# A change to a kernel

A Trainium2 kernel in raw Bass. Each change is traced through the code before it is run; then its result is given, and at the end why.

## The inputs

The reference program's inputs, by name, type and shape:

~~~text
x: float32 [8, 256, 512]
ctx_2048: float32 [8, 256, 512]
L0_xattn_ssm_kernel: float32 [32, 512]
L0_xattn_D: float32 [32]
L0_ffn_gate_up_packed: int32 [2816, 64]
L0_ffn_gate_up_scales: float16 [4, 2816]
L0_ffn_down_packed: int32 [512, 176]
L0_ffn_down_scales: float16 [11, 512]
~~~

## The kernel

This version passes the check below. Parts that the changes do not touch are left out, as marked.

~~~python
from contextlib import ExitStack
import concourse.bass as bass
from concourse import mybir
F32 = mybir.dt.float32
F16 = mybir.dt.float16
I32 = mybir.dt.int32
ALU = mybir.AluOpType
ACT = mybir.ActivationFunctionType
AX = mybir.AxisListType
RMAX = bass.bass_isa.ReduceOp.max
P = 128
EXPONENT = 0x7F800000
TINY = 1e-30
TAP_BITS = 13
CTX_BITS = 6
XLN_BITS = 11
W_BITS = 11
CODE_BITS = 14
H_BITS = 10
LN_EPS = 1e-5
RMS_EPS = 1e-6
def over(ap, *dims):
    return bass.AP(ap.tensor, ap.offset, [ap.ap[0], *dims])
class Chain:
    def __init__(self, eng, sem):
        self.eng, self.sem, self.base, self.n = eng, sem, 0, 0
# ... lines 27 to 30 left out
    def enter(self, turn, per_turn):
        self.start, self.per = self.n, per_turn
        self.base, self.n = turn * per_turn + self.start, 0
    def leave(self, turns):
        assert self.n == self.per, (self.n, self.per)
        self.base, self.n = 0, self.start + turns * self.per
def xattn_ffn(nc, x, ctx, ssm_kernel, D, gate_up_packed, gate_up_scales, down_packed, down_scales, out):
    B, HD, L = x.shape
    H = ssm_kernel.shape[0]
    CH = HD // H
    GROUPS = 4
    HG = H // GROUPS
    TOK = HG * CH * B
    NT = TOK // P
    LB = L // P
    HC = CH * B
    ROWS = 12
    HW = ROWS * B
    NP_ = 4 * HC + HC // 2
    I = gate_up_packed.shape[0] // 2
    IT = I // P
    OT = 2 * IT
    PAD = P + L
    WG = gate_up_packed.shape[1]
    WD = down_packed.shape[1]
    assert TOK == 512 and CH == 8 and B == 8 and LB == 4 and NT == 4
    x_t = x.rearrange("b (t r) l -> t r b l", r=P // B)
    ctx_t = ctx.rearrange("b (t r) l -> t r b l", r=P // B)
    out_t = out.rearrange("b (t r) l -> t r b l", r=P // B)
    with ExitStack() as stack:
        def sb(name, shape, dt):
            return stack.enter_context(nc.sbuf_tensor(name, shape, dt))
        def sem(name):
            return stack.enter_context(nc.semaphore(name))
        xt = sb("xt", [P, 2, NT, L], F32)
# ... lines 66 to 70 left out
        prod = sb("prod", [P, LB * NP_], F32)
        kv = sb("kv", [P, 2, 2, LB * NP_], F16)
# ... lines 73 to 77 left out
        wgu = sb("wgu", [P, 2, LB, 2 * I], F16)
        wd = sb("wd", [P, 2, IT, L], F16)
        hT = sb("hT", [P, IT, 2, TOK], F16)
        sg = sb("sg", [P, 2, TOK], F32)
        junk = sb("junk", [P, L], mybir.dt.bfloat16)
        ident = sb("ident", [P, P], F32)
        identh = sb("identh", [P, P], F16)
# ... lines 85 to 88 left out
        sc = sb("sc", [P, 4 * OT + 4 * IT], F32)
# ... lines 90 to 95 left out
        taps = aT[0:H, 0, :]
        pads = aT[0:H, 1:4, :].rearrange("p a l -> p (a l)").bitcast(F16)[:, 0:2 * PAD] \
            .rearrange("p (s n) -> p s n", s=2)
        CHUNK = 4 * L
        stage = hT[:, :, :, :].rearrange("p a b t -> p (a b t)")
        codes = stage[:, 0:CHUNK]
        whole = stage[:, CHUNK:3 * CHUNK].bitcast(F32)
        w_hi = stage[:, 3 * CHUNK:4 * CHUNK]
        w_lo = stage[:, 4 * CHUNK:5 * CHUNK]
        early = xlT[:, :, :, :].rearrange("p a b t -> p (a b t)").bitcast(I32)
        packed_gu = early[:, 0:OT * WG].rearrange("p (t w) -> p t w", t=OT)
        signs = early[:, OT * WG:OT * WG + CHUNK // 8]
        packed_d = sg[:, :, :].rearrange("p a t -> p (a t)").bitcast(I32)[:, 0:4 * WD] \
            .rearrange("p (t w) -> p t w", t=4)
        scale_rows = sb("scale_rows", [P, 2, P], F16)
        gs_rows = scale_rows[0:4 * OT, 0, :]
        ds_rows = scale_rows[0:4 * IT, 1, :]
        psA = stack.enter_context(nc.psum_tensor("psA", [P, 4, 512], F32))
        psF = stack.enter_context(nc.psum_tensor("psF", [P, 4, 512], F32))
        toe_dram = nc.dram_tensor("toe_scratch", [H, 2 * PAD], F16, kind="Internal").ap()
        pow_dram = nc.dram_tensor("pow_scratch", [H], F32, kind="Internal").ap()
        taps_in = sem("taps_in")
        scales_in = sem("scales_in")
        gu_in = sem("gu_in")
        down_in = sem("down_in")
        x_in = sem("x_in")
# ... lines 122 to 124 left out
        stored = sem("stored")
# ... lines 126 to 131 left out
        scales_ready = sem("scales_ready")
        codes_ready = sem("codes_ready")
        whole_ready = sem("whole_ready")
        whi_ready = sem("whi_ready")
        wlo_ready = sem("wlo_ready")
        w_turned = sem("w_turned")
        bank_left = sem("bank_left")
# ... lines 139 to 141 left out
        ctx_placed = sem("ctx_placed")
# ... lines 143 to 145 left out
        kv_hi = sem("kv_hi")
        kv_lo = sem("kv_lo")
        conv_done = sem("conv_done")
# ... lines 149 to 162 left out
        h_lo = sem("h_lo")
        y_done = sem("y_done")
        y_squared = sem("y_squared")
        result_ready = sem("result_ready")
        dve_link = sem("dve_link")
        pool_link = sem("pool_link")
        chunks = [(False, t, min(4, OT - t)) for t in range(0, OT, 4)] + [(True, t, 1) for t in range(4)]
        NCH = len(chunks)
        def placed_before(c):
            return sum(6 if d else 2 * LB for d, _, _ in chunks[:c])
        def turned_before(c):
            return sum(3 if d else LB for d, _, _ in chunks[:c])
        def place(eng, copy, c, first):
            down, t0, nt = chunks[c]
            for k in range(first, 3 if down else LB, 2):
                eng.wait_ge(w_turned, turned_before(c) + k + 1)
                bank = psF[:, k, :].bitcast(F16)
                for part in range(2):
                    if down:
                        b0, nb = 4 * k, min(4, IT - 4 * k)
                        src = bank[:, part * 512:part * 512 + nb * P].rearrange("p (b o) -> p b o", o=P)
                        dst = wd[:, part, b0:b0 + nb, t0 * P:(t0 + 1) * P]
                    else:
                        src = bank[:, part * 512:part * 512 + nt * P].rearrange("p (w e j) -> p w j e", j=4, e=2)
                        dst = wgu[:, part, k, t0 * P:(t0 + nt) * P].rearrange("p (w j e) -> p w j e", j=4, e=2)
                    copy(dst, src).then_inc(bank_left, 1)
        block = stack.enter_context(nc.Block())
        @block.sync
        def _(sp):
            sp.dma_start(taps, ssm_kernel).then_inc(taps_in, 16)
            sp.dma_start(cst[0:H, 0:1], D.rearrange("(h a) -> h a", a=1)).then_inc(taps_in, 16)
            def load(dst, src, g, s):
                for t in range(NT):
                    sp.dma_start(dst[:, t, :], src[bass.ds(g * NT + t, 1)].rearrange("o r b l -> (o r) b l"))\
                        .then_inc(s, 16)
            load(ct, ctx_t, 0, ctx_in)
            sp.dma_start(packed_gu, gate_up_packed.rearrange("(t o) w -> o t w", o=P)).then_inc(gu_in, 16)
            sp.dma_start(gs_rows, gate_up_scales.rearrange("g (t o) -> (g t) o", o=P)).then_inc(scales_in, 16)
            sp.dma_start(ds_rows, down_scales.rearrange("g (t o) -> (g t) o", o=P)).then_inc(scales_in, 16)
            load(xt[:, 0], x_t, 0, x_in)
            sp.wait_ge(taps_ready, 1)
            sp.dma_start(toe_dram, pads.rearrange("p s n -> p (s n)")).then_inc(stored, 16)
            sp.dma_start(pow_dram.rearrange("(h a) -> h a", a=1), cst[0:H, 3:4]).then_inc(stored, 16)
            sp.wait_ge(stored, 32)
            sp.dma_start(kcol[:, :], bass.AP(pow_dram.tensor, 0, [[0, P], [1, H]])).then_inc(pow_in, 16)
            def load_toeplitz(n, par):
                row = toe_dram[bass.ds(n, 1)]
                sp.dma_start(toe[:, par], bass.AP(row.tensor, row.offset + 1, [[1, P], [PAD, 2], [1, L]]))\
                    .then_inc(toe_in[par], 16)
            for s in range(HG):
                if s >= 2:
                    sp.wait_ge(conv_done, s - 1)
                load_toeplitz(s, s % 2)
                if s == 0:
                    sp.dma_start(packed_d, down_packed.rearrange("(t o) w -> o t w", o=P)).then_inc(down_in, 16)
            with sp.Fori(0, GROUPS - 1) as g:
                sp.wait_ge(stored, 64 * g + 32)
                slot = (g + 1) % 2
                for t in range(NT):
                    sp.dma_start(xt[:, bass.ds(slot, 1), t, :].rearrange("p a l -> p (a l)"),
                                 x_t[bass.ds((g + 1) * NT + t, 1)].rearrange("o r b l -> (o r) b l")).then_inc(x_in, 16)
                sp.wait_ge(xl_turned, 4 * g + 4)
                load(ct, ctx_t, g + 1, ctx_in)
                for s in range(HG):
                    sp.wait_ge(conv_done, 8 * g + 7 + s)
                    load_toeplitz(8 * g + 8 + s, s % 2)
        @block.gpsimd
        def _(pool):
            nc.gpsimd.memset(aT[0:H, 1:4, :], 0.0).then_inc(zeroed, 1)
            nc.gpsimd.memset(ident[:, :], 0.0).then_inc(pool_link, 1)
            nc.gpsimd.memset(identh[:, :], 0.0).then_inc(pool_link, 1)
            pool.wait_ge(pool_link, 2)
            for m in (ident, identh):
                nc.gpsimd.affine_select(out=m[:, :], in_=m[:, :], compare_op=ALU.not_equal, fill=1.0, base=0,
                                        pattern=[[-1, P]], channel_multiplier=1).then_inc(ident_made, 1)
            nc.gpsimd.memset(z[:, :, :, :], 0.0).then_inc(zeroed, 1)
            pool.wait_ge(scale_max, 1)
            nc.gpsimd.partition_all_reduce(cst[:, 6:8], cst[:, 4:6], P, RMAX).then_inc(scale_all, 1)
            def head(n, s):
                if not isinstance(n, int) or n:
                    pool.wait_ge(kv_lo, n)
                k = kT[:, 0, s, 0:HC]
                nc.gpsimd.tensor_tensor(
                    over(prod[:, 0:1], [NP_, LB], [HC, 4], [1, HC]), over(k, [HG * HW, LB], [0, 4], [1, HC]),
                    over(k, [HG * HW, LB], [B, 4], [1, HC]), ALU.mult)
                nc.gpsimd.tensor_tensor(
                    over(prod[:, 4 * HC:4 * HC + 1], [NP_, LB], [1, HC // 2]), over(k, [HG * HW, LB], [1, HC // 2]),
                    over(kT[:, 0, s, HC // 2:HC], [HG * HW, LB], [1, HC // 2]), ALU.mult).then_inc(prod_done, 1)
            def chunk(c):
                down, t0, nt = chunks[c]
                if c == 0:
                    pool.wait_ge(scales_ready, 1)
                pool.wait_ge(codes_ready, c + 1)
                if c:
                    pool.wait_ge(wlo_ready, c)
                if down:
                    n = IT * P
                    w, v = whole[:, 0:n].rearrange("p (g k) -> p g k", k=P), codes[:, 0:n].rearrange("p (g k) -> p g k", k=P)
                    s_ = over(sc[:, 4 * OT + t0:4 * OT + t0 + 1], [4, IT], [0, P])
                else:
                    n = nt * L
                    w = whole[:, 0:n].rearrange("p (t g k) -> p t g k", g=4, k=P)
                    v = codes[:, 0:n].rearrange("p (t g k) -> p t g k", g=4, k=P)
                    s_ = over(sc[:, t0:t0 + 1], [1, nt], [OT, 4], [0, P])
                nc.gpsimd.tensor_tensor(w, v, s_, ALU.mult).then_inc(whole_ready, 1)
                pool.wait_ge(whi_ready, c + 1)
                if c:
                    pool.wait_ge(w_turned, turned_before(c))
                nc.gpsimd.tensor_tensor(w_lo[:, 0:n], whole[:, 0:n], w_hi[:, 0:n], ALU.subtract).then_inc(wlo_ready, 1)
            pool.wait_ge(ctx_placed, 4)
            for c in range(NCH):
                if c < HG:
                    head(c, c)
                chunk(c)
            with pool.Fori(0, GROUPS - 1) as g:
                pool.wait_ge(ctx_placed, 4 * g + 8)
                for s in range(HG):
                    head(8 * g + 8 + s, s)
        @block.vector
        def _(dve):
            link = Chain(dve, dve_link)
            V = nc.vector
            def col(i):
                return small[:, i, :]
# ... lines 287 to 330 left out
            def prep_x(G, slot_x):
                dve.wait_ge(x_in, 64 * G + 64)
                V.tensor_scalar(col(3), col(1), 2.0 ** -CTX_BITS, None, ALU.mult)
                for t in range(NT):
                    last = V.bn_stats(stats[:, t, :], slot_x(t))
                link(last)
                moments()
                link(V.tensor_tensor(col(5), col(5), col(1), ALU.mult))
                kg = kc[:, G:G + 1, :] if isinstance(G, int) else kc[:, bass.ds(G, 1), :]
                link(V.tensor_tensor(col(5), col(5), kg.rearrange("p a t -> p (a t)"), ALU.mult))
                for t in range(NT):
                    last = V.tensor_scalar(qn[:, t, :], slot_x(t), col(12)[:, t:t + 1], col(5)[:, t:t + 1],
                                           ALU.subtract, ALU.mult)
                last.then_inc(q_scaled, 1)
            def split_low(n, par):
                dve.wait_ge(kv_hi, n + 1)
                V.tensor_tensor(kv[:, par, 1, :], prod[:, :], kv[:, par, 0, :], ALU.subtract).then_inc(kv_lo, 1)
            def attend(n, s, G):
                dve.wait_ge(conv_done, n + 1)
                if s == 0:
                    dve.wait_ge(q_placed, 4 * G + 4)
                yv, q = psA[:, 0, 0:1], qT[:, 0, s, 0:1]
                qd = qT[:, 0, s, B:B + 1]
                QS, ZS = HG * HW, 8 * HW
# ... lines 355 to 360 left out
                V.tensor_tensor(over(z[:, 0, 7, HC // 2:HC], [ZS, LB], [HC // 2, 2], [1, HC // 2]),
                                over(psA[:, 0, 4 * HC:4 * HC + 1], [512, LB], [0, 2], [1, HC // 2]),
                                over(q, [QS, LB], [HC // 2, 2], [1, HC // 2]), ALU.mult).then_inc(conv_used, 1)
                dve.wait_ge(conv_used, n + 1)
                z8, tail = z[:, :, :, 0:HC], z[:, :, :, HC:HW]
                link(V.tensor_tensor(z8[:, :, 0:4], z8[:, :, 0:4], z8[:, :, 4:8], ALU.add))
                link(V.tensor_tensor(ze[:, :, :, :], tail[:, :, 4:6], tail[:, :, 6:8], ALU.add))
# ... lines 368 to 373 left out
            def post(G, slot_x):
                for t in range(NT):
                    dve.wait_ge(back_turned, 4 * G + t + 1)
                    if t:
                        dve.wait_ge(x2_ready, 4 * G + t)
                    V.scalar_tensor_tensor(slot_x(t), psA[:, t, :], col(3)[:, t:t + 1], slot_x(t),
                                           ALU.mult, ALU.add).then_inc(x2_ready, 1)
                    if t:
                        V.bn_stats(stats[:, t - 1, :], slot_x(t - 1))
                dve.wait_ge(x2_ready, 4 * G + 4)
                V.memset(col(14), 0.0)
                link(V.bn_stats(stats[:, NT - 1, :], slot_x(NT - 1)))
                moments()
                link(V.tensor_scalar(col(5), col(5), 2.0 ** XLN_BITS, None, ALU.mult))
                for t in range(NT):
                    V.tensor_scalar(xf[:, t, :].rearrange("p (w j e) -> p w j e", j=4, e=2),
                                    slot_x(t).rearrange("p (w e j) -> p w j e", j=4, e=2),
                                    col(12)[:, t:t + 1], col(5)[:, t:t + 1],
                                    ALU.subtract, ALU.mult).then_inc(xf_ready, 1)
                for t in range(NT):
                    dve.wait_ge(xh_ready, 4 * G + t + 1)
                    V.tensor_tensor(xl[:, t, :], xf[:, t, :], xh[:, t, :], ALU.subtract).then_inc(xl_ready, 1)
            def scales():
# ... lines 397 to 406 left out
                V.tensor_scalar(sc[:, 4 * OT:], sc[:, 4 * OT:], cst[:, 11:12], big, ALU.mult, ALU.mult)\
                    .then_inc(scales_ready, 1)
                link(V.tensor_scalar(cst[:, 12:13], cst[:, 8:9], 2.0 ** -(XLN_BITS + W_BITS), None, ALU.mult))
                link(V.tensor_scalar(cst[:, 13:14], cst[:, 10:11], 2.0 ** -(XLN_BITS + W_BITS + H_BITS), None, ALU.mult))
# ... lines 411 to 413 left out
                link(V.tensor_tensor(cst[:, 15:16], cst[:, 14:15], cst[:, 14:15], ALU.mult))
                link(V.tensor_scalar(cst[:, 15:16], cst[:, 15:16], RMS_EPS, TINY ** -1, ALU.mult, ALU.min))
            def unpack(c):
                down, t0, nt = chunks[c]
                if c == 0:
                    dve.wait_ge(gu_in, 16)
                if down:
                    dve.wait_ge(down_in, 16)
                if c:
                    dve.wait_ge(whole_ready, c)
                src = packed_d[:, t0, :] if down else \
                    packed_gu[:, t0:t0 + nt, :].rearrange("p t w -> p (t w)")
                words = WD if down else nt * WG
                c32 = codes[:, 0:8 * words].bitcast(I32).rearrange("p (w j) -> p j w", j=4)
                for j in range(4):
                    shift = 9 - 4 * j
                    op = ALU.logical_shift_left if shift > 0 else ALU.logical_shift_right
                    V.tensor_scalar(c32[:, j, :], src, abs(shift), 0x0E000E00, op, ALU.bitwise_and)
                    link(V.tensor_scalar(signs[:, 0:words], src, 12 - 4 * j, -0x7FFF8000,
                                         ALU.logical_shift_left, ALU.bitwise_and))
                    last = V.tensor_tensor(c32[:, j, :], c32[:, j, :], signs[:, 0:words], ALU.bitwise_or)
                    if j < 3:
                        link(last)
                last.then_inc(codes_ready, 1)
            def pair(N, p):
                par = p % 2
                dve.wait_ge(up_done, N + 1)
                dve.wait_ge(silu_done, N + 1)
                V.scalar_tensor_tensor(sg[:, par, :], psF[:, 2 * par + 1, :], cst[:, 13:14], sg[:, par, :],
                                       ALU.mult, ALU.mult).then_inc(h_ready, 1)
                dve.wait_ge(h_hi, N + 1)
                V.tensor_tensor(hT[:, p, 1, :], sg[:, par, :], hT[:, p, 0, :], ALU.subtract).then_inc(h_lo, 1)
            def finish(g, slot_x):
                dve.wait_ge(y_squared, 4 * g + 4)
                link(V.tensor_scalar(col(8), ss[:, :], 1.0 / L, cst[:, 15:16], ALU.mult, ALU.add))
                rsqrt(col(8), col(9), col(10), col(11))
                for t in range(NT):
                    V.scalar_tensor_tensor(slot_x(t), y[:, t, :], col(9)[:, t:t + 1], slot_x(t),
                                           ALU.mult, ALU.add).then_inc(result_ready, 1)
            def first_slot(t):
                return xt[:, 0, t, :]
            prep_ctx(0)
            dve.wait_ge(pow_in, 16)
            for e in range(2):
                rows = slice(64 * e, 64 * e + 64)
                last = V.tensor_copy(kc[rows, :, :].rearrange("p a t -> p (a t)"), kcol[rows, e::2])
            link(last)
            prep_x(0, first_slot)
            scales()
            dve.wait_ge(zeroed, 2)
            split_low(0, 0)
            for c in range(NCH):
                if c < HG:
                    attend(c, c, 0)
                unpack(c)
                if c + 1 < HG:
                    split_low(c + 1, (c + 1) % 2)
                if c:
                    place(dve, V.tensor_copy, c - 1, 1)
            post(0, first_slot)
            place(dve, V.tensor_copy, NCH - 1, 1)
            with dve.Fori(0, GROUPS - 1) as g:
                link.enter(g, LINKS)
                def this_slot(t):
                    return xt[:, bass.ds(g % 2, 1), t, :].rearrange("p a l -> p (a l)")
                def next_slot(t):
                    return xt[:, bass.ds((g + 1) % 2, 1), t, :].rearrange("p a l -> p (a l)")
                prep_ctx(g + 1)
                pair(11 * g, 0)
                prep_x(g + 1, next_slot)
                pair(11 * g + 1, 1)
                split_low(8 * g + 8, 0)
                pair(11 * g + 2, 2)
                for s in range(HG):
                    if s + 1 < HG:
                        split_low(8 * g + 9 + s, (s + 1) % 2)
                    attend(8 * g + 8 + s, s, g + 1)
                    pair(11 * g + 3 + s, 3 + s)
                post(g + 1, next_slot)
                finish(g, this_slot)
                link.leave(GROUPS - 1)
            last_group = GROUPS - 1
            for p in range(IT):
                pair(IT * last_group + p, p)
            finish(last_group, lambda t: xt[:, last_group % 2, t, :])
        @block.scalar
        def _(act):
            S = nc.scalar
            def copy(dst, src):
                return S.activation(dst, src, ACT.Copy)
            def turn_in(dst, turned, placed, G):
                for b in range(LB):
                    act.wait_ge(turned, 4 * G + b + 1)
                    src = psA[:, b, :].rearrange("p (h c) -> p h c", h=HG)
                    copy(dst[:, b, :, 0:HC], src)
                    copy(dst[:, b, :, HC:HW], src[:, :, 0:HC // 2]).then_inc(placed, 1)
            def split_high(n, par):
                act.wait_ge(prod_done, n + 1)
                if not isinstance(n, int) or n >= 2:
                    act.wait_ge(conv_done, n - 1)
                copy(kv[:, par, 0, :], prod[:, :]).then_inc(kv_hi, 1)
            def silu(N, p):
                par = p % 2
                act.wait_ge(gate_done, N + 1)
                if p >= 2:
                    act.wait_ge(h_lo, N - 1)
                S.activation(sg[:, par, :], psF[:, 2 * par, :], ACT.Silu, scale=cst[:, 12:13]).then_inc(silu_done, 1)
            def high(N, p):
                act.wait_ge(h_ready, N + 1)
                copy(hT[:, p, 0, :], sg[:, p % 2, :]).then_inc(h_hi, 1)
            def rows_high(G):
                for t in range(NT):
                    act.wait_ge(xf_ready, 4 * G + t + 1)
                    copy(xh[:, t, :], xf[:, t, :]).then_inc(xh_ready, 1)
            def rows_in(G):
                for b in range(LB):
                    act.wait_ge(xl_turned, 4 * G + b + 1)
                    copy(xlT[:, :, b, :], psA[:, b, :].bitcast(F16).rearrange("p (s t) -> p s t", s=2))\
                        .then_inc(xl_placed, 1)
            UNIT_BANK = [2, 3, 0, 1]
            def take_y(g, t):
                act.wait_ge(y_done, 4 * g + t + 1)
                copy(y[:, t, :], psF[:, UNIT_BANK[t], :]).then_inc(bank_left, 1)
                act.wait_ge(bank_left, placed_before(NCH) + 4 * g + t + 1)
                S.activation(junk[:, :], y[:, t, :], ACT.Square, accum_out=ss[:, t:t + 1]).then_inc(y_squared, 1)
            def store(g, t, src):
                act.wait_ge(result_ready, 4 * g + t + 1)
                act.dma_start(out_t[bass.ds(g * NT + t, 1)].rearrange("o r b l -> (o r) b l"), src).then_inc(stored, 16)
            turn_in(kT, ctx_turned, ctx_placed, 0)
            split_high(0, 0)
            turn_in(qT, q_turned, q_placed, 0)
            for c in range(NCH):
                down, _, nt = chunks[c]
                n = IT * P if down else nt * L
                act.wait_ge(whole_ready, c + 1)
                if c:
                    act.wait_ge(w_turned, turned_before(c))
                copy(w_hi[:, 0:n], whole[:, 0:n]).then_inc(whi_ready, 1)
                if c + 1 < HG:
                    split_high(c + 1, (c + 1) % 2)
                if c:
                    place(act, copy, c - 1, 0)
            place(act, copy, NCH - 1, 0)
            rows_high(0)
            rows_in(0)
            with act.Fori(0, GROUPS - 1) as g:
                silu(11 * g, 0)
                high(11 * g, 0)
                turn_in(kT, ctx_turned, ctx_placed, g + 1)
                silu(11 * g + 1, 1)
                high(11 * g + 1, 1)
                turn_in(qT, q_turned, q_placed, g + 1)
                split_high(8 * g + 8, 0)
                silu(11 * g + 2, 2)
                high(11 * g + 2, 2)
                for s in range(HG):
                    if s + 1 < HG:
                        split_high(8 * g + 9 + s, (s + 1) % 2)
                    silu(11 * g + 3 + s, 3 + s)
                    high(11 * g + 3 + s, 3 + s)
                take_y(g, 0)
                take_y(g, 1)
                rows_high(g + 1)
# ... lines 577 to 591 left out
        def _(pe):
            T = nc.tensor
            def turn_rows(src, G, ready, turned, placed_need):
                pe.wait_ge(ready, G + 1)
                for b in range(LB):
                    if placed_need is not None:
                        pe.wait_ge(placed_need[0], placed_need[1](b))
                    for t in range(NT):
                        last = T.transpose(psA[:, b, t * P:(t + 1) * P], src[:, t, b * P:(b + 1) * P], ident[:, :])
                    last.then_inc(turned, 1)
            def convolve(n, s, G):
                par = s % 2
                pe.wait_ge(toe_in[par], 8 * n + 16 - 8 * par)
                pe.wait_ge(kv_lo, n + 1)
                if s == 0:
                    pe.wait_ge(q_placed, 4 * G + 4)
                else:
                    pe.wait_ge(conv_used, n)
                for l in range(LB):
                    for m in range(l + 1):
                        for i, (a, b) in enumerate(((0, 0), (1, 0), (0, 1))):
                            last = T.matmul(psA[:, l, 0:NP_], toe[:, par, a, (l - m) * P:(l - m + 1) * P],
                                            kv[:, par, b, m * NP_:(m + 1) * NP_],
                                            start=(m == 0 and i == 0), stop=(m == l and i == 2))
                last.then_inc(conv_done, 1)
# ... lines 617 to 632 left out
            PARTS = ((0, 0), (1, 0), (0, 1))
            def pair(N, g, p):
                par = p % 2
                if p == 0:
                    pe.wait_ge(xl_placed, 4 * g + 4)
                    pe.wait_ge(bank_left, placed_before(NCH) + 4 * g)
                elif p >= 2:
                    pe.wait_ge(h_ready, N - 1)
                for which, done in ((0, gate_done), (1, up_done)):
                    c0 = which * I + p * P
                    for k in range(LB):
                        for i, (a, b) in enumerate(PARTS):
                            last = T.matmul(psF[:, 2 * par + which, :], wgu[:, a, k, c0:c0 + P], xlT[:, b, k, :],
                                            start=(k == 0 and i == 0), stop=(k == LB - 1 and i == 2))
                    last.then_inc(done, 1)
            UNIT_BANK = [2, 3, 0, 1]
            def unit(g, t):
                if t == 0:
                    pe.wait_ge(h_ready, 11 * g + 10)
                for p in range(IT):
                    if t == 0:
                        pe.wait_ge(h_lo, 11 * g + p + 1)
                    for i, (a, b) in enumerate(PARTS):
                        last = T.matmul(psF[:, UNIT_BANK[t], :], hT[:, p, b, t * P:(t + 1) * P], wd[:, a, p, :],
                                        start=(p == 0 and i == 0), stop=(p == IT - 1 and i == 2))
                last.then_inc(y_done, 1)
            def turn_weights(c):
                down, t0, nt = chunks[c]
                pe.wait_ge(wlo_ready, c + 1)
                if c:
                    pe.wait_ge(bank_left, placed_before(c))
                if down:
                    for k in range(3):
                        nb = min(4, IT - 4 * k)
                        bank = psF[:, k, :].bitcast(F16)
                        for s, src in enumerate((w_hi, w_lo)):
                            for b in range(nb):
                                blk = 4 * k + b
                                last = T.transpose(bank[:, s * 512 + b * P:s * 512 + (b + 1) * P],
                                                   src[:, blk * P:(blk + 1) * P], identh[:, :])
                        last.then_inc(w_turned, 1)
                else:
                    for k in range(LB):
                        bank = psF[:, k, :].bitcast(F16)
                        for s, src in enumerate((w_hi, w_lo)):
                            for t in range(nt):
                                last = T.transpose(bank[:, s * 512 + t * P:s * 512 + (t + 1) * P],
                                                   src[:, t * L + k * P:t * L + (k + 1) * P], identh[:, :])
                        last.then_inc(w_turned, 1)
            pe.wait_ge(ident_made, 2)
            turn_rows(cn, 0, ctx_scaled, ctx_turned, None)
            turn_rows(qn, 0, q_scaled, q_turned, (ctx_placed, lambda b: b + 1))
            pe.wait_ge(scales_in, 32)
            scale_bank = psF[:, 0, :].bitcast(F16)
            T.transpose(scale_bank[:, 0:4 * OT], gs_rows, identh[0:4 * OT, 0:4 * OT]).then_inc(scales_turned, 1)
            T.transpose(scale_bank[:, 4 * OT:4 * OT + 4 * IT], ds_rows, identh[0:4 * IT, 0:4 * IT])\
                .then_inc(scales_turned, 1)
            for c in range(NCH):
                if c < HG:
                    convolve(c, c, 0)
                turn_weights(c)
            turn_back(0)
            turn_split(0)
# ... lines 696 to 715 left out
LINKS = 93
_INS = ['x', 'ctx_2048', 'L0_xattn_ssm_kernel', 'L0_xattn_D', 'L0_ffn_gate_up_packed', 'L0_ffn_gate_up_scales',
        'L0_ffn_down_packed', 'L0_ffn_down_scales']
_OUTS = [((8, 256, 512), 'float32')]
def kernel(**inputs):
# ... lines 721 to 726 left out
    for name in _INS:
        a = _np.ascontiguousarray(inputs[name])
        arrays[f"in_{name}_dram"] = a
        args.append(nc.dram_tensor(f"in_{name}_dram", a.shape, _mybir.dt.from_np(a.dtype), kind="ExternalInput").ap())
    for i, (shape, dtype) in enumerate(_OUTS):
        dt = _mybir.dt.from_np(_np.dtype(dtype))
        args.append(nc.dram_tensor(f"out_{i}_dram", shape, dt, kind="ExternalOutput").ap())
# ... lines 734 to 737 left out
~~~

## The check

Each version is built for the chip and then run in the instruction-level simulator with its race detector on. The run must end, and the outputs must be finite and agree with the reference within bounds. A version can fail by a data race, a semaphore race, a deadlock, NaN or inf, wrong values, a read of memory that it has not written, or a refusal by the build. The simulator fills memory that was never written with NaN and refuses most reads of bytes that still belong to an earlier tile.

## Change 1, to the kernel above

~~~diff
--- before.py
+++ after.py
@@ -96,15 +96,14 @@
         taps = aT[0:H, 0, :]
         pads = aT[0:H, 1:4, :].rearrange("p a l -> p (a l)").bitcast(F16)[:, 0:2 * PAD] \
             .rearrange("p (s n) -> p s n", s=2)
-        CHUNK = 4 * L
+        CHUNK = 2 * L
         stage = hT[:, :, :, :].rearrange("p a b t -> p (a b t)")
-        codes = stage[:, 0:CHUNK]
-        whole = stage[:, CHUNK:3 * CHUNK].bitcast(F32)
-        w_hi = stage[:, 3 * CHUNK:4 * CHUNK]
-        w_lo = stage[:, 4 * CHUNK:5 * CHUNK]
+        codes, whole, w_hi, w_lo = ([stage[:, a:b] for a, b in ((o, o + n), (o + 5 * CHUNK, o + n + 5 * CHUNK))]
+                                    for o, n in ((0, CHUNK), (CHUNK, 2 * CHUNK), (3 * CHUNK, CHUNK), (4 * CHUNK, CHUNK)))
+        whole = [w.bitcast(F32) for w in whole]
         early = xlT[:, :, :, :].rearrange("p a b t -> p (a b t)").bitcast(I32)
         packed_gu = early[:, 0:OT * WG].rearrange("p (t w) -> p t w", t=OT)
-        signs = early[:, OT * WG:OT * WG + CHUNK // 8]
+        signs = early[:, OT * WG:OT * WG + CHUNK // 2]
         packed_d = sg[:, :, :].rearrange("p a t -> p (a t)").bitcast(I32)[:, 0:4 * WD] \
             .rearrange("p (t w) -> p t w", t=4)
         scale_rows = sb("scale_rows", [P, 2, P], F16)
@@ -166,26 +165,12 @@
         result_ready = sem("result_ready")
         dve_link = sem("dve_link")
         pool_link = sem("pool_link")
-        chunks = [(False, t, min(4, OT - t)) for t in range(0, OT, 4)] + [(True, t, 1) for t in range(4)]
+        DOWN_BLOCKS = ((0, 6), (6, IT))
+        chunks = [(False, t, range(t, min(t + 2, OT))) for t in range(0, OT, 2)] \
+            + [(True, t, range(*b)) for t in range(4) for b in DOWN_BLOCKS]
         NCH = len(chunks)
-        def placed_before(c):
-            return sum(6 if d else 2 * LB for d, _, _ in chunks[:c])
-        def turned_before(c):
-            return sum(3 if d else LB for d, _, _ in chunks[:c])
-        def place(eng, copy, c, first):
-            down, t0, nt = chunks[c]
-            for k in range(first, 3 if down else LB, 2):
-                eng.wait_ge(w_turned, turned_before(c) + k + 1)
-                bank = psF[:, k, :].bitcast(F16)
-                for part in range(2):
-                    if down:
-                        b0, nb = 4 * k, min(4, IT - 4 * k)
-                        src = bank[:, part * 512:part * 512 + nb * P].rearrange("p (b o) -> p b o", o=P)
-                        dst = wd[:, part, b0:b0 + nb, t0 * P:(t0 + 1) * P]
-                    else:
-                        src = bank[:, part * 512:part * 512 + nt * P].rearrange("p (w e j) -> p w j e", j=4, e=2)
-                        dst = wgu[:, part, k, t0 * P:(t0 + nt) * P].rearrange("p (w j e) -> p w j e", j=4, e=2)
-                    copy(dst, src).then_inc(bank_left, 1)
+        BEFORE = NCH - 2 * HG
+        assert BEFORE == 3
         block = stack.enter_context(nc.Block())
         @block.sync
         def _(sp):
@@ -216,13 +201,12 @@
                 if s == 0:
                     sp.dma_start(packed_d, down_packed.rearrange("(t o) w -> o t w", o=P)).then_inc(down_in, 16)
             with sp.Fori(0, GROUPS - 1) as g:
-                sp.wait_ge(stored, 64 * g + 32)
-                slot = (g + 1) % 2
-                for t in range(NT):
-                    sp.dma_start(xt[:, bass.ds(slot, 1), t, :].rearrange("p a l -> p (a l)"),
-                                 x_t[bass.ds((g + 1) * NT + t, 1)].rearrange("o r b l -> (o r) b l")).then_inc(x_in, 16)
                 sp.wait_ge(xl_turned, 4 * g + 4)
                 load(ct, ctx_t, g + 1, ctx_in)
+                sp.wait_ge(stored, 64 * g + 32)
+                for t in range(NT):
+                    sp.dma_start(xt[:, bass.ds((g + 1) % 2, 1), t, :].rearrange("p a l -> p (a l)"),
+                                 x_t[bass.ds((g + 1) * NT + t, 1)].rearrange("o r b l -> (o r) b l")).then_inc(x_in, 16)
                 for s in range(HG):
                     sp.wait_ge(conv_done, 8 * g + 7 + s)
                     load_toeplitz(8 * g + 8 + s, s % 2)
@@ -248,32 +232,55 @@
                 nc.gpsimd.tensor_tensor(
                     over(prod[:, 4 * HC:4 * HC + 1], [NP_, LB], [1, HC // 2]), over(k, [HG * HW, LB], [1, HC // 2]),
                     over(kT[:, 0, s, HC // 2:HC], [HG * HW, LB], [1, HC // 2]), ALU.mult).then_inc(prod_done, 1)
-            def chunk(c):
-                down, t0, nt = chunks[c]
-                if c == 0:
-                    pool.wait_ge(scales_ready, 1)
+            def shape(c, v):
+                down, t0, part = chunks[c]
+                n = len(part) * (P if down else L)
+                return v[:, 0:n].rearrange("p (g k) -> p g k", k=P) if down else \
+                    v[:, 0:n].rearrange("p (t g k) -> p t g k", g=4, k=P)
+            def scale_weights(c):
+                down, t0, part = chunks[c]
                 pool.wait_ge(codes_ready, c + 1)
+                if down:
+                    at = 4 * OT + 4 * part[0] + t0
+                    by = over(sc[:, at:at + 1], [4, len(part)], [0, P])
+                else:
+                    by = over(sc[:, t0:t0 + 1], [1, len(part)], [OT, 4], [0, P])
+                if c >= 2:
+                    pool.wait_ge(wlo_ready, c - 1)
+                nc.gpsimd.tensor_tensor(shape(c, whole[c % 2]), shape(c, codes[c % 2]), by, ALU.mult)\
+                    .then_inc(whole_ready, 1)
+            def low_weights(c):
+                down, t0, part = chunks[c]
+                n = len(part) * (P if down else L)
+                pool.wait_ge(whi_ready, c + 1)
+                if c >= 2:
+                    pool.wait_ge(w_turned, 2 * c - 2)
+                nc.gpsimd.tensor_tensor(w_lo[c % 2][:, 0:n], whole[c % 2][:, 0:n], w_hi[c % 2][:, 0:n],
+                                        ALU.subtract).then_inc(wlo_ready, 1)
+            def low_products(n, par):
+                pool.wait_ge(kv_hi, n + 1)
+                if n >= 2:
+                    pool.wait_ge(conv_done, n - 1)
+                nc.gpsimd.tensor_tensor(kv[:, par, 1, :], prod[:, :], kv[:, par, 0, :], ALU.subtract).then_inc(kv_lo, 1)
+            pool.wait_ge(ctx_placed, 4)
+            head(0, 0)
+            low_products(0, 0)
+            pool.wait_ge(scales_ready, 1)
+            for c in range(BEFORE):
+                scale_weights(c)
                 if c:
-                    pool.wait_ge(wlo_ready, c)
-                if down:
-                    n = IT * P
-                    w, v = whole[:, 0:n].rearrange("p (g k) -> p g k", k=P), codes[:, 0:n].rearrange("p (g k) -> p g k", k=P)
-                    s_ = over(sc[:, 4 * OT + t0:4 * OT + t0 + 1], [4, IT], [0, P])
-                else:
-                    n = nt * L
-                    w = whole[:, 0:n].rearrange("p (t g k) -> p t g k", g=4, k=P)
-                    v = codes[:, 0:n].rearrange("p (t g k) -> p t g k", g=4, k=P)
-                    s_ = over(sc[:, t0:t0 + 1], [1, nt], [OT, 4], [0, P])
-                nc.gpsimd.tensor_tensor(w, v, s_, ALU.mult).then_inc(whole_ready, 1)
-                pool.wait_ge(whi_ready, c + 1)
-                if c:
-                    pool.wait_ge(w_turned, turned_before(c))
-                nc.gpsimd.tensor_tensor(w_lo[:, 0:n], whole[:, 0:n], w_hi[:, 0:n], ALU.subtract).then_inc(wlo_ready, 1)
-            pool.wait_ge(ctx_placed, 4)
-            for c in range(NCH):
-                if c < HG:
-                    head(c, c)
-                chunk(c)
+                    low_weights(c - 1)
+            for s in range(HG):
+                c = BEFORE + 2 * s
+                if s + 1 < HG:
+                    head(s + 1, s + 1)
+                scale_weights(c)
+                if s + 1 < HG:
+                    low_products(s + 1, (s + 1) % 2)
+                low_weights(c - 1)
+                scale_weights(c + 1)
+                low_weights(c)
+            low_weights(NCH - 1)
             with pool.Fori(0, GROUPS - 1) as g:
                 pool.wait_ge(ctx_placed, 4 * g + 8)
                 for s in range(HG):
@@ -345,7 +352,7 @@
             def split_low(n, par):
                 dve.wait_ge(kv_hi, n + 1)
                 V.tensor_tensor(kv[:, par, 1, :], prod[:, :], kv[:, par, 0, :], ALU.subtract).then_inc(kv_lo, 1)
-            def attend(n, s, G):
+            def terms(n, s, G):
                 dve.wait_ge(conv_done, n + 1)
                 if s == 0:
                     dve.wait_ge(q_placed, 4 * G + 4)
@@ -361,6 +368,7 @@
                 V.tensor_tensor(over(z[:, 0, 7, HC // 2:HC], [ZS, LB], [HC // 2, 2], [1, HC // 2]),
                                 over(psA[:, 0, 4 * HC:4 * HC + 1], [512, LB], [0, 2], [1, HC // 2]),
                                 over(q, [QS, LB], [HC // 2, 2], [1, HC // 2]), ALU.mult).then_inc(conv_used, 1)
+            def sum_terms(n, s):
                 dve.wait_ge(conv_used, n + 1)
                 z8, tail = z[:, :, :, 0:HC], z[:, :, :, HC:HW]
                 link(V.tensor_tensor(z8[:, :, 0:4], z8[:, :, 0:4], z8[:, :, 4:8], ALU.add))
@@ -414,35 +422,34 @@
                 link(V.tensor_tensor(cst[:, 15:16], cst[:, 14:15], cst[:, 14:15], ALU.mult))
                 link(V.tensor_scalar(cst[:, 15:16], cst[:, 15:16], RMS_EPS, TINY ** -1, ALU.mult, ALU.min))
             def unpack(c):
-                down, t0, nt = chunks[c]
-                if c == 0:
-                    dve.wait_ge(gu_in, 16)
+                down, t0, part = chunks[c]
+                if c >= 2:
+                    dve.wait_ge(whole_ready, c - 1)
                 if down:
-                    dve.wait_ge(down_in, 16)
-                if c:
-                    dve.wait_ge(whole_ready, c)
-                src = packed_d[:, t0, :] if down else \
-                    packed_gu[:, t0:t0 + nt, :].rearrange("p t w -> p (t w)")
-                words = WD if down else nt * WG
-                c32 = codes[:, 0:8 * words].bitcast(I32).rearrange("p (w j) -> p j w", j=4)
+                    words = len(part) * P // 8
+                    src = packed_d[:, t0, part[0] * P // 8:part[0] * P // 8 + words]
+                else:
+                    words = len(part) * WG
+                    src = packed_gu[:, t0:t0 + len(part), :].rearrange("p t w -> p (t w)")
+                c32 = codes[c % 2][:, 0:8 * words].bitcast(I32).rearrange("p (w j) -> p j w", j=4)
+                sign = signs[:, 0:4 * words].rearrange("p (j w) -> p j w", j=4)
                 for j in range(4):
                     shift = 9 - 4 * j
                     op = ALU.logical_shift_left if shift > 0 else ALU.logical_shift_right
                     V.tensor_scalar(c32[:, j, :], src, abs(shift), 0x0E000E00, op, ALU.bitwise_and)
-                    link(V.tensor_scalar(signs[:, 0:words], src, 12 - 4 * j, -0x7FFF8000,
-                                         ALU.logical_shift_left, ALU.bitwise_and))
-                    last = V.tensor_tensor(c32[:, j, :], c32[:, j, :], signs[:, 0:words], ALU.bitwise_or)
-                    if j < 3:
-                        link(last)
-                last.then_inc(codes_ready, 1)
-            def pair(N, p):
+                    last = V.tensor_scalar(sign[:, j, :], src, 12 - 4 * j, -0x7FFF8000,
+                                           ALU.logical_shift_left, ALU.bitwise_and)
+                link(last)
+                V.tensor_tensor(c32, c32, sign, ALU.bitwise_or).then_inc(codes_ready, 1)
+            def gated(N, p):
                 par = p % 2
                 dve.wait_ge(up_done, N + 1)
                 dve.wait_ge(silu_done, N + 1)
                 V.scalar_tensor_tensor(sg[:, par, :], psF[:, 2 * par + 1, :], cst[:, 13:14], sg[:, par, :],
                                        ALU.mult, ALU.mult).then_inc(h_ready, 1)
+            def gated_low(N, p):
                 dve.wait_ge(h_hi, N + 1)
-                V.tensor_tensor(hT[:, p, 1, :], sg[:, par, :], hT[:, p, 0, :], ALU.subtract).then_inc(h_lo, 1)
+                V.tensor_tensor(hT[:, p, 1, :], sg[:, p % 2, :], hT[:, p, 0, :], ALU.subtract).then_inc(h_lo, 1)
             def finish(g, slot_x):
                 dve.wait_ge(y_squared, 4 * g + 4)
                 link(V.tensor_scalar(col(8), ss[:, :], 1.0 / L, cst[:, 15:16], ALU.mult, ALU.add))
@@ -460,41 +467,47 @@
             link(last)
             prep_x(0, first_slot)
             scales()
+            dve.wait_ge(gu_in, 16)
+            dve.wait_ge(down_in, 16)
+            for c in range(BEFORE):
+                unpack(c)
             dve.wait_ge(zeroed, 2)
-            split_low(0, 0)
-            for c in range(NCH):
-                if c < HG:
-                    attend(c, c, 0)
-                unpack(c)
-                if c + 1 < HG:
-                    split_low(c + 1, (c + 1) % 2)
-                if c:
-                    place(dve, V.tensor_copy, c - 1, 1)
+            for s in range(HG):
+                terms(s, s, 0)
+                unpack(BEFORE + 2 * s)
+                sum_terms(s, s)
+                unpack(BEFORE + 2 * s + 1)
             post(0, first_slot)
-            place(dve, V.tensor_copy, NCH - 1, 1)
             with dve.Fori(0, GROUPS - 1) as g:
                 link.enter(g, LINKS)
                 def this_slot(t):
                     return xt[:, bass.ds(g % 2, 1), t, :].rearrange("p a l -> p (a l)")
                 def next_slot(t):
                     return xt[:, bass.ds((g + 1) % 2, 1), t, :].rearrange("p a l -> p (a l)")
+                N, n = IT * g, HG * (g + 1)
                 prep_ctx(g + 1)
-                pair(11 * g, 0)
+                gated(N, 0)
+                gated_low(N, 0)
                 prep_x(g + 1, next_slot)
-                pair(11 * g + 1, 1)
-                split_low(8 * g + 8, 0)
-                pair(11 * g + 2, 2)
+                gated(N + 1, 1)
+                gated_low(N + 1, 1)
+                split_low(n, 0)
+                gated(N + 2, 2)
                 for s in range(HG):
+                    terms(n + s, s, g + 1)
                     if s + 1 < HG:
-                        split_low(8 * g + 9 + s, (s + 1) % 2)
-                    attend(8 * g + 8 + s, s, g + 1)
-                    pair(11 * g + 3 + s, 3 + s)
+                        split_low(n + s + 1, (s + 1) % 2)
+                    gated_low(N + s + 2, s + 2)
+                    sum_terms(n + s, s)
+                    gated(N + s + 3, s + 3)
+                gated_low(N + IT - 1, IT - 1)
                 post(g + 1, next_slot)
                 finish(g, this_slot)
                 link.leave(GROUPS - 1)
             last_group = GROUPS - 1
             for p in range(IT):
-                pair(IT * last_group + p, p)
+                gated(IT * last_group + p, p)
+                gated_low(IT * last_group + p, p)
             finish(last_group, lambda t: xt[:, last_group % 2, t, :])
         @block.scalar
         def _(act):
@@ -534,7 +547,7 @@
             def take_y(g, t):
                 act.wait_ge(y_done, 4 * g + t + 1)
                 copy(y[:, t, :], psF[:, UNIT_BANK[t], :]).then_inc(bank_left, 1)
-                act.wait_ge(bank_left, placed_before(NCH) + 4 * g + t + 1)
+                act.wait_ge(bank_left, 2 * NCH + 4 * g + t + 1)
                 S.activation(junk[:, :], y[:, t, :], ACT.Square, accum_out=ss[:, t:t + 1]).then_inc(y_squared, 1)
             def store(g, t, src):
                 act.wait_ge(result_ready, 4 * g + t + 1)
@@ -542,35 +555,55 @@
             turn_in(kT, ctx_turned, ctx_placed, 0)
             split_high(0, 0)
             turn_in(qT, q_turned, q_placed, 0)
-            for c in range(NCH):
-                down, _, nt = chunks[c]
-                n = IT * P if down else nt * L
+            def high_weights(c):
+                down, t0, part = chunks[c]
+                n = len(part) * (P if down else L)
                 act.wait_ge(whole_ready, c + 1)
-                if c:
-                    act.wait_ge(w_turned, turned_before(c))
-                copy(w_hi[:, 0:n], whole[:, 0:n]).then_inc(whi_ready, 1)
-                if c + 1 < HG:
-                    split_high(c + 1, (c + 1) % 2)
-                if c:
-                    place(act, copy, c - 1, 0)
-            place(act, copy, NCH - 1, 0)
+                if c >= 2:
+                    act.wait_ge(w_turned, 2 * c - 2)
+                copy(w_hi[c % 2][:, 0:n], whole[c % 2][:, 0:n]).then_inc(whi_ready, 1)
+            def place(c):
+                down, t0, part = chunks[c]
+                for i in range(2):
+                    act.wait_ge(w_turned, 2 * c + i + 1)
+                    bank = psF[:, 2 * (c % 2) + i, :].bitcast(F16)
+                    if down:
+                        copy(wd[:, i, part[0]:part[-1] + 1, t0 * P:(t0 + 1) * P],
+                             bank[:, 0:len(part) * P].rearrange("p (b o) -> p b o", o=P)).then_inc(bank_left, 1)
+                    else:
+                        n = len(part) * P
+                        copy(wgu[:, :, 2 * i:2 * i + 2, t0 * P:t0 * P + n],
+                             bank[:, 0:4 * n].rearrange("p (s k o) -> p s k o", s=2, k=2)).then_inc(bank_left, 1)
+            high_weights(0)
+            for c in range(1, BEFORE):
+                high_weights(c)
+                place(c - 1)
+            for s in range(HG):
+                if s + 1 < HG:
+                    split_high(s + 1, (s + 1) % 2)
+                for c in (BEFORE + 2 * s, BEFORE + 2 * s + 1):
+                    high_weights(c)
+                    place(c - 1)
+            place(NCH - 1)
             rows_high(0)
             rows_in(0)
             with act.Fori(0, GROUPS - 1) as g:
-                silu(11 * g, 0)
-                high(11 * g, 0)
+                N, n = IT * g, HG * (g + 1)
+                silu(N, 0)
+                high(N, 0)
                 turn_in(kT, ctx_turned, ctx_placed, g + 1)
-                silu(11 * g + 1, 1)
-                high(11 * g + 1, 1)
+                silu(N + 1, 1)
+                high(N + 1, 1)
                 turn_in(qT, q_turned, q_placed, g + 1)
-                split_high(8 * g + 8, 0)
-                silu(11 * g + 2, 2)
-                high(11 * g + 2, 2)
+                split_high(n, 0)
+                silu(N + 2, 2)
+                high(N + 2, 2)
+                split_high(n + 1, 1)
                 for s in range(HG):
-                    if s + 1 < HG:
-                        split_high(8 * g + 9 + s, (s + 1) % 2)
-                    silu(11 * g + 3 + s, 3 + s)
-                    high(11 * g + 3 + s, 3 + s)
+                    silu(N + 3 + s, 3 + s)
+                    if s + 2 < HG:
+                        split_high(n + s + 2, s % 2)
+                    high(N + 3 + s, 3 + s)
                 take_y(g, 0)
                 take_y(g, 1)
                 rows_high(g + 1)
@@ -635,7 +668,7 @@
                 par = p % 2
                 if p == 0:
                     pe.wait_ge(xl_placed, 4 * g + 4)
-                    pe.wait_ge(bank_left, placed_before(NCH) + 4 * g)
+                    pe.wait_ge(bank_left, 2 * NCH + 4 * g)
                 elif p >= 2:
                     pe.wait_ge(h_ready, N - 1)
                 for which, done in ((0, gate_done), (1, up_done)):
@@ -657,28 +690,26 @@
                                         start=(p == 0 and i == 0), stop=(p == IT - 1 and i == 2))
                 last.then_inc(y_done, 1)
             def turn_weights(c):
-                down, t0, nt = chunks[c]
+                down, t0, part = chunks[c]
                 pe.wait_ge(wlo_ready, c + 1)
-                if c:
-                    pe.wait_ge(bank_left, placed_before(c))
-                if down:
-                    for k in range(3):
-                        nb = min(4, IT - 4 * k)
-                        bank = psF[:, k, :].bitcast(F16)
-                        for s, src in enumerate((w_hi, w_lo)):
-                            for b in range(nb):
-                                blk = 4 * k + b
-                                last = T.transpose(bank[:, s * 512 + b * P:s * 512 + (b + 1) * P],
-                                                   src[:, blk * P:(blk + 1) * P], identh[:, :])
-                        last.then_inc(w_turned, 1)
-                else:
-                    for k in range(LB):
-                        bank = psF[:, k, :].bitcast(F16)
-                        for s, src in enumerate((w_hi, w_lo)):
-                            for t in range(nt):
-                                last = T.transpose(bank[:, s * 512 + t * P:s * 512 + (t + 1) * P],
-                                                   src[:, t * L + k * P:t * L + (k + 1) * P], identh[:, :])
-                        last.then_inc(w_turned, 1)
+                if c >= 2:
+                    pe.wait_ge(bank_left, 2 * c - 2)
+                parts = (w_hi[c % 2], w_lo[c % 2])
+                for i in range(2):
+                    bank = psF[:, 2 * (c % 2) + i, :].bitcast(F16)
+                    if down:
+                        for b in range(len(part)):
+                            src = parts[i][:, b * P:(b + 1) * P].rearrange("p (w j e) -> p w e j", j=4, e=2)
+                            last = T.transpose(bank[:, b * P:(b + 1) * P], src, identh[:, :])
+                    else:
+                        at = 0
+                        for src in parts:
+                            for k in (2 * i, 2 * i + 1):
+                                for t in range(len(part)):
+                                    last = T.transpose(bank[:, at:at + P],
+                                                       src[:, t * L + k * P:t * L + (k + 1) * P], identh[:, :])
+                                    at += P
+                    last.then_inc(w_turned, 1)
             pe.wait_ge(ident_made, 2)
             turn_rows(cn, 0, ctx_scaled, ctx_turned, None)
             turn_rows(qn, 0, q_scaled, q_turned, (ctx_placed, lambda b: b + 1))
@@ -687,9 +718,11 @@
             T.transpose(scale_bank[:, 0:4 * OT], gs_rows, identh[0:4 * OT, 0:4 * OT]).then_inc(scales_turned, 1)
             T.transpose(scale_bank[:, 4 * OT:4 * OT + 4 * IT], ds_rows, identh[0:4 * IT, 0:4 * IT])\
                 .then_inc(scales_turned, 1)
-            for c in range(NCH):
-                if c < HG:
-                    convolve(c, c, 0)
+            for s in range(HG):
+                convolve(s, s, 0)
+                turn_weights(2 * s)
+                turn_weights(2 * s + 1)
+            for c in range(2 * HG, NCH):
                 turn_weights(c)
             turn_back(0)
             turn_split(0)
~~~

### Trace

1. Hunks in order.
- Staging: `CHUNK = 2 * L`; `codes`, `whole`, `w_hi`, `w_lo` become pairs of views of `hT`; `signs` grows inside `xlT`.
- Chunk list: two gate/up tiles per chunk, two down pieces per tile; `BEFORE`; the shared `place` goes.
- sync: the `ct` load moves ahead of the `xt` load.
- gpsimd: `chunk` splits into `scale_weights` and `low_weights`; `low_products` writes `kv[.,1]`.
- vector: `attend` splits into `terms` and `sum_terms`; `unpack` is reworked; `pair` splits; prologue and loop are reordered.
- scalar: `high_weights`, a `place` on ACT only, the loop reordered.
- tensor: `turn_weights` uses two psF banks per chunk; the `bank_left` counts change.

2. Sizes. HG=8, L=512, I=11*128, so IT=11, OT=22, WG=64, WD=176. `hT` holds 11*2*512=11264 f16 per partition; two sets of 5*1024 take 10240. `early` is 2048 int32; `signs` is 1408 to 1408+512=1920. A gate chunk has 128 words, so signs need 512 and codes need 8*128=1024=CHUNK. A down piece of 6 blocks has 96 words. All fit. NCH = 11+8 = 19, so `assert BEFORE == 3` holds.

3. Does the weight order survive? Codes lie as (w j e), with true order (w e j). Formerly gate/up output columns were permuted to match the down codes. Now `wgu` columns stay in true order, and the down source is read with `"p (w j e) -> p w e j"`, so transposed row w*8+e*4+j comes from code w*8+j*2+e. Thus `wd` partitions are in true order and match `hT`. The gate/up input permutation in `post`, which writes `xf`, is untouched. The values agree.
The operand has three free dims with strides 8, 1, 2 and 128 columns in all. The Trainium skill's SBUF page says an operand is a start address with step/count pairs in a 4-D layout, later dims stepping along the partition; this form stays inside that.

4. Banks. Gate: bank i receives s=hi/lo, k=2i and 2i+1, t=0 and 1, which is 8*128 f16 = 2048 bytes, exactly one bank. `place` reads `"p (s k o)"` with o=256, the same order. Down: bank i receives part i, 6*128 f16 = 1536 bytes, and goes to `wd[:, i, part[0]:part[-1]+1]`. The scale address `4*OT+4*part[0]+t0` with step 4 equals the former address. Chunk c uses banks 2*(c%2)+i; PE waits `bank_left` 2c-2, meaning chunks through c-2 are placed. ACT reads bank i only after `w_turned` 2c+i+1, while PE writes another bank. No collision. `scale_bank` was bank 0; `turn_weights(0)` waits `wlo_ready`, downstream of `scales_ready`; `scales` itself is partly left out.

5. Buffer reuse. `unpack(c)` waits `whole_ready` c-1: chunk c-2 consumed. `scale_weights(c)` waits `wlo_ready` c-1, which also implies `whi_ready` c-1. `high_weights` and `low_weights` wait `w_turned` 2c-2. Every pair has its guard.

6. Can the prologue deadlock? DVE waits `down_in` early; SP issues that load after `load_toeplitz(0)` with no `conv_done` wait ahead of it, and its `pow` steps were already waited for. Pool: head 0, low 0, sw0, sw1, lw0, sw2, lw1. `unpack(2)` needs `whole_ready` 1: sw0. `place(0)` needs PE `turn_weights(0)` after `convolve(0)`, which needs `kv_lo` 1 from Pool before any chunk.
Trip s=0: head 1; sw3 needs `unpack(3)`, after `terms(0)`, needing `conv_done` 1. Low 1 needs `kv_hi` 2, after `place(1)`, needing lw1, already issued. sw4 needs lw2, just before it.
Middle trip s=3: sw9 follows `terms(3)`, needing `convolve(3)`, behind `turn_weights(5)`, needing lw5. In trip s=1 Pool runs lw4 (c-1) and lw5 (c), so that precedes. Low 4 needs `split_high(4)`, behind `place(7)`, needing lw7 from trip s=2.
Last: lw18 comes, PE finishes 16, 17, 18; `place(18)` follows. It ends.

7. `kv` and `kv_lo`. In group 0 Pool makes 8 increments; `low_products(n)` for n>=2 waits `conv_done` n-1, so the last user of that parity is done. `head(n)` waits `kv_lo` n before it overwrites `prod`. DVE takes over at n=8, where `kv_hi` 9 depends on `prod_done` 9, which waited `kv_lo` 8. The two incrementing engines are ordered.

8. Loop. DVE: `split_low(n)`, gated 2, then `terms`, `split_low(n+s+1)`, low s+2, sum, gated s+3. ACT `split_high(n+1)` needs head n+1, released by `kv_lo` n+1, already produced. For s=0, silu 3 waits `h_lo` N+2, which is low 1; gated 3 waits silu 3; high 3 waits gated 3; low 3 comes in s=1. ACT `split_high(n+2)` sits between silu 3 and high 3 and needs `kv_lo` n+2, issued by DVE before gated 3. s=7 ends with low 9, gated 10, then low 10. `pair` waits `h_ready` N-1 as before. The PE loop order is left out, but the diff does not alter it and these waits supply the same counts.
`sg` parity: gated s+3 follows silu s+3, which waited for the low of the same parity. `LINKS` still counts the same in-loop links, since `unpack` is outside the loop and the split of `attend` adds none.

9. SP swap. Both waits remain; `stored` 64g+32 depends on the previous trip's stores, and `xl_turned` 4g+4 on the earlier `post`. Neither depends on the load it now follows or precedes. The `xt` slot is still guarded by `stored`.

10. Links inside `unpack`. Eight `tensor_scalar` results feed one `bitwise_or`; `link(last)` waits on the eighth. Do the first seven count as finished? The Trainium skill's VectorE page shows the danger of a same-engine read-after-write, and says one intervening op or a semaphore removes it; its PSUM page calls this queue strict FIFO. The printed kernel already uses a last-instruction signal this way, as in `link(last)` after four `bn_stats`. Closed by that wait.

11. Is `signs` reused too early? `unpack(1)` writes `signs` with no wait on `unpack(0)`'s `bitwise_or`, which reads them; formerly `if j < 3: link(last)` and `whole_ready` covered this. It is a write-after-read on one VectorE. The next write to `signs` is preceded by a `tensor_scalar` into the other `codes` buffer, and the VectorE page says a next op does not start until the 8-stage pipe empties unless it is not held. All these operands start at partition 0, so they need not be held; still, the earlier instruction streams its inputs ahead of the later one's output in FIFO order, with one whole instruction between. The hazard the page measured is read-after-write. This closes with a remaining doubt.

12. Removed waits: DVE's half of `place` goes, with its `bank_left` increments; the totals 2*NCH appear in `pair` and `take_y` alike. `hT` and `xlT` are reused only after all turns: `rows_in(0)` follows `place(18)`, and PE pair 0 waits `bank_left` 38. `sg`, holding `packed_d`, is first rewritten by silu 0, after that too.

13. Weighing: counts, banks, order and deadlock paths close. The riskiest new access is the unlinked reuse of `signs`, closed by VectorE's queue order and the intervening `V.tensor_scalar(c32[:, j, :], ...)`; next is the strided transpose source, a legal access pattern. Left-out lines inside `sum_terms` remain unjudged. The forecast is a pass.

Verdict before the run: it passes the check (chance of passing: 76 in 100).

### Result

The version was refused by the build.

~~~text
AssertionError: matmul: the stationary operand (lhsT) lowers to [[11264, 128], [8, 16], [1, 2], [2, 4]], which must be a [K, M] pattern with exactly one free dimension (got 4 dims including the partition dim); slice or rearrange lhsT so its free dims merge (the compiler back end: "RHS AP can only have one free dimension")
  line 767, in kernel: xattn_ffn(nc, *args)
  line 624, in xattn_ffn: @block.tensor
  line 724, in _: turn_weights(2 * s + 1)
  line 703, in turn_weights: last = T.transpose(bank[:, b * P:(b + 1) * P], src, identh[:, :])
~~~

## Trying a fix

The build refuses the stationary operand of a down transpose. `turn_weights(2 * s + 1)` at s=1 is chunk 3, the 12th gate/up tile pair having no part in it only if chunks 0 to 10 are gate; the first down chunk is 11, so s=5. There `src` is a 128-column block read as `"p (w j e) -> p w e j"`: beside the partition pair [11264, 128] stand [8, 16], [1, 2] and [2, 4]. Stride e=1 and stride j=2 in swapped order cannot merge. The change moved the permutation from the old `wgu` copy into this read. A repair must give w_hi and w_lo in true order with one free dimension. Writing them permuted in `high_weights` and `low_weights` needs three free dims, as printed copies use, and no new count. The gate transposes already read plain slices.

~~~diff
--- before.py
+++ after.py
@@ -172,4 +172,6 @@
         BEFORE = NCH - 2 * HG
         assert BEFORE == 3
+        def ordered(c, v, stored_as):
+            return v.rearrange("p (" + stored_as + ") -> p w e j", j=4, e=2) if chunks[c][0] else v
         block = stack.enter_context(nc.Block())
         @block.sync
@@ -256,5 +258,7 @@
                 if c >= 2:
                     pool.wait_ge(w_turned, 2 * c - 2)
-                nc.gpsimd.tensor_tensor(w_lo[c % 2][:, 0:n], whole[c % 2][:, 0:n], w_hi[c % 2][:, 0:n],
+                nc.gpsimd.tensor_tensor(ordered(c, w_lo[c % 2][:, 0:n], "w e j"),
+                                        ordered(c, whole[c % 2][:, 0:n], "w j e"),
+                                        ordered(c, w_hi[c % 2][:, 0:n], "w e j"),
                                         ALU.subtract).then_inc(wlo_ready, 1)
             def low_products(n, par):
@@ -562,5 +566,6 @@
                 if c >= 2:
                     act.wait_ge(w_turned, 2 * c - 2)
-                copy(w_hi[c % 2][:, 0:n], whole[c % 2][:, 0:n]).then_inc(whi_ready, 1)
+                copy(ordered(c, w_hi[c % 2][:, 0:n], "w e j"),
+                     ordered(c, whole[c % 2][:, 0:n], "w j e")).then_inc(whi_ready, 1)
             def place(c):
                 down, t0, part = chunks[c]
@@ -700,5 +705,5 @@
                     if down:
                         for b in range(len(part)):
-                            src = parts[i][:, b * P:(b + 1) * P].rearrange("p (w j e) -> p w e j", j=4, e=2)
+                            src = parts[i][:, b * P:(b + 1) * P]
                             last = T.transpose(bank[:, b * P:(b + 1) * P], src, identh[:, :])
                     else:
~~~

Each down transpose now reads 128 adjacent columns, one free dimension. Element w*8+e*4+j of w_hi and w_lo comes from w*8+j*2+e of whole, the order that `wd` needs, and gate chunks are untouched. Buffers, waits and counts stay the same. The new operands have three free dims, like those in `head`. What may still show is a fault that the refusal hid, first the reuse of `signs` without a wait between chunks. Chance of passing: 73 in 100.

The patched version failed with a data race.

~~~text
RaceCondition: Single-core race (core 0)
WRITE(xlT) without proper synchronization with prior op READ(xlT) which is DVE instruction #75, but this WRITE is only synchronized with DVE instructions through #74.
Prior Instruction I-602 : DVE TensorTensor wait:S[dve_link]>=45 out=[dt.int32@hT_set:[[5632, 128], [1, 4], [4, 128]]] in=[dt.int32@hT_set:[[5632, 128], [1, 4], [4, 128]], dt.int32@xlT_set+1408:[[2048, 128], [1, 512]]] op=AluOpType.bitwise_or  update:S[codes_ready]++1
Current Instruction I-604 : DVE TensorScalarPtr out=[dt.int32@xlT_set+1408:[[2048, 128], [1, 128]]] in=[dt.int32@xlT_set+128:[[2048, 128], [1, 128]], 12, -2147450880] op0=AluOpType.logical_shift_left reverse0=False op1=AluOpType.bitwise_and reverse1=False apply_transpose=False is_tensor_scalar_addr=False is_scalar_tensor_tensor=False is_tensor_tensor_scan=False negate_second_output=False 
~~~

### A second try, on top of the first

The first fault is gone: the build now takes the down transposes, and another fault that the refusal hid shows, the one that step 11 of the trace doubted. The prior instruction is the last `bitwise_or` of `unpack(0)`: it writes `codes[0]`, reads 512 words of `signs` at offset 1408, and increments `codes_ready`. The current one is the first sign shift of `unpack(1)`, writing 128 of those words from `src` at offset 128, chunk 1's words. It is ordered only through #74, the reader is #75. `codes` and `whole` became pairs, but `signs` stayed single, and `whole_ready` c-1 covers only chunk c-2. So every chunk from 1 on has this gap. A repair can order each `unpack` after the previous `bitwise_or`, which `codes_ready` c states exactly; a second `signs` of 512 words would end past 2048 in `xlT`.

~~~diff
--- before.py
+++ after.py
@@ -428,4 +428,6 @@
             def unpack(c):
                 down, t0, part = chunks[c]
+                if c:
+                    dve.wait_ge(codes_ready, c)
                 if c >= 2:
                     dve.wait_ge(whole_ready, c - 1)
~~~

Before chunk c writes `signs`, DVE waits for its own c-th `codes_ready` increment, issued earlier in its queue, so the reader has finished and no deadlock can come of it. Nothing else increments that semaphore, and no chain count such as `LINKS` changes. `kv`, `prod`, `whole`, `w_hi` and `w_lo` have waits that cover their reuse. The risk left is a further hidden race in the reordered loop or in left-out lines of `sum_terms`. Chance of passing: 79 in 100.

The patched version passed the check.

The run confirms both mends together; neither was proven alone in a passing run, nor run on a chip. The two patches together cure both faults and keep the change. The race is the detector's report; no run here shows wrong values from it. "So every chunk from 1 on has this gap" is too wide: the `link` calls in `sum_terms` likely order chunks 4, 6, to 18 already, so there the wait is spare. The first try's "A repair must give w_hi and w_lo in true order" is too narrow: permuting the `wgu` columns again, as before the change, would also match the down codes. The wait on `codes_ready` c also stands before the first `c32` shift, which writes the other `codes` buffer and did not need it.

## Why change 1 failed

The first rule is the builder's: the stationary operand of a transpose must lower to one free dimension. It comes from the message, which quotes the compiler back end. Before the change the down branch took plain 128-column slices, and the copies of `place` did the reordering.

The second rule is the race detector's: a write on DVE must be ordered by a wait or an explicit drain after the earlier DVE instruction that read the same bytes; queue order and one instruction in between did not satisfy it. Before the change `unpack(c)` waited for `whole_ready` c. Pool raises that count only after `codes_ready` c, so the wait also covered the last `bitwise_or` of chunk c-1. Within a chunk, `if j < 3: link(last)` did the same. The change let `unpack` run one chunk further ahead, for the sake of the paired `codes`, and thereby took that cover from the single `signs`.

On a chip. The build refuses this version, so no program exists and nothing reaches a chip.

The trace in hindsight. Step 3 went wrong. It found the operand's form, "strides 8, 1, 2", and passed it because "this form stays inside that", meaning the general 4-D layout. It assumed that this is enough for a stationary operand. The printed code hinted otherwise: every stationary operand visible in the passing version, such as `toe[:, par, a, ...]`, `wgu[:, a, k, c0:c0 + P]` and the `turn_weights` sources, is one contiguous run. That hint was suspicion, not proof. Step 13 repeated the error as "a legal access pattern".

Step 11 named the second fault and then closed it "with a remaining doubt". It set the case apart because the page's measured hazard is read-after-write, but the check also wants a write-after-read on one engine ordered. The first try's run reported that race between `unpack(0)` and `unpack(1)`, and the patched version, with `dve.wait_ge(codes_ready, c)`, passed. Step 13 leaned on queue order for the same reuse.

Step 10 holds: the patched version keeps that `link(last)` and passed.

To carry over. When a change moves a permutation into the stationary operand of a TensorE matmul with no `perf_mode`, which in a transpose is the data, work out the lowered steps and counts and check that the free dimensions merge into one, since the builder refuses such a stationary operand with more. When it doubles some buffers and relaxes their wait, check each buffer left single that the old wait also covered.
